# A change to a kernel

A Trainium2 kernel in raw Bass. Each change is traced through the code before it is run; then its result is given, and at the end why.

## The inputs

From the reference program:

~~~python
kernel_name = 'mk_vit_tower_postln_d1_tok_img256_r4_991035'
~~~

The reference program's inputs, by name, type and shape:

~~~text
x: float32 [16, 3, 128, 128]
L0_tok_conv_w: float32 [64, 3, 16, 16]
L0_tok_conv_b: float32 [64]
L0_tok_ln_w: float32 [64]
L0_tok_ln_b: float32 [64]
L0_tok_qkv_w: float32 [192, 64]
L0_tok_qkv_b: float32 [192]
L0_tok_proj_w: float32 [64, 64]
L0_tok_proj_b: float32 [64]
L0_tok_ff_w1: float32 [256, 64]
L0_tok_ff_b1: float32 [256]
L0_tok_ff_w2: float32 [64, 256]
L0_tok_ff_b2: float32 [64]
L0_attn_Wq: float32 [64, 64]
L0_attn_bq: float32 [64]
L0_attn_Wk: float32 [64, 64]
L0_attn_bk: float32 [64]
L0_attn_Wv: float32 [64, 64]
L0_attn_bv: float32 [64]
L0_attn_beta: float32 [2]
L0_ffn_ln1_w: float32 [64]
L0_ffn_ln2_w: float32 [64]
L0_ffn_wq: float32 [64, 64]
L0_ffn_wk: float32 [32, 64]
L0_ffn_wv: float32 [32, 64]
L0_ffn_wo: float32 [64, 64]
L0_ffn_router_w: float32 [8, 64]
L0_ffn_w1: float32 [8, 170, 64]
L0_ffn_w2: float32 [8, 64, 170]
L0_ffn_w3: float32 [8, 170, 64]
~~~

## The kernel

This version passes the check below. Parts that the changes do not touch are left out, as marked.

~~~python
import math
from contextlib import ExitStack
import concourse.bass as bass
from concourse import mybir
ALU = mybir.AluOpType
ACT = mybir.ActivationFunctionType
AX = mybir.AxisListType.X
F32 = mybir.dt.float32
F32R = mybir.dt.float32r
BF16 = mybir.dt.bfloat16
P = 128
B, C, IMG, PATCH = 16, 3, 128, 16
GRID = IMG // PATCH
N = GRID * GRID
D = 64
HALF = 64
COLS = B * N * D // P
HC = COLS // 2
KCH = C * PATCH * PATCH // P
W8 = B // 2
HEADS, HD = 8, 8
SLOTS = HEADS // 2
FF = 256
FH, FHD, FKV = 4, 16, 2
NE, HID = 8, 170
REST = HID - P
PER_REST = P // REST
RESTS = -(-NE // PER_REST)
CH = RESTS + NE
UPBUF = 3
def experts_of(chunk):
    if chunk < RESTS:
        return range(chunk * PER_REST, min((chunk + 1) * PER_REST, NE))
    return range(chunk - RESTS, chunk - RESTS + 1)
DOWN_AT = [D * n for n in range(CH + 1)]
EPS = 1e-5
EPS_RMS = 1e-6
XW = 2 * COLS + D
PAIR = 4 * HC
PACK_A = dict(ident=P, conv_b=1, centring=P, pos=N, ln_w=1, ln_b=1, ln2=1)
PACK_B = dict(ff1=FF, ff1_b=2, ff2=2 * D, ff2_b=1, wq=P, wk=P, wv=P, proj=P, bq=2, bk=1, bv=1, bp=1,
              slot_mask=SLOTS, group_mask=2)
PACK_C = dict(aq=P, ak=P, av=P, abq=1, abk=1, abv=D, beta=2, cosines=2 * N,
              fq=P, fq_turned=P, fk=P, fk_turned=P, fv=2 * FKV * FHD, fo=P, router=NE, rope_cos=N, rope_sin=N,
              causal=2 * N, fhead_mask=FH // 2, rank=NE, ln1=1, pick=2 * NE, pick_rest=2 * RESTS * PER_REST)
PACK_D = dict(up=2 * CH * P)
PACK_E = dict(down=DOWN_AT[CH])
def width(pack):
    return sum(pack.values())
def columns(pack, name):
    at = 0
    for key, n in pack.items():
        if key == name:
            return slice(at, at + n)
        at += n
    raise KeyError(name)
def build(nc, x0, x1, pack_a, pack_b, pack_c, pack_d, pack_e, out):
    with ExitStack() as ctx:
        def sb(name, shape, dt=F32):
            return ctx.enter_context(nc.sbuf_tensor(name, shape, dt))
        made = {}
        def sem(name):
            if name not in made:
                made[name] = ctx.enter_context(nc.semaphore(name))
            return made[name]
        idle_bf = sb("idle_bf", [P, 512], BF16)
        PS = ctx.enter_context(nc.psum_tensor("PS", [P, 8, 512], F32))
        A = sb("pack_a_sb", [P, width(PACK_A)])
        Bp = sb("pack_b_sb", [P, width(PACK_B)])
# ... lines 70 to 74 left out
        def a(name):
            return A[:, columns(PACK_A, name)]
        def b(name):
            return Bp[:, columns(PACK_B, name)]
        def c(name):
            return Cp[:, columns(PACK_C, name)]
# ... lines 81 to 85 left out
        kf = sb("kf", [P, COLS])
# ... lines 87 to 99 left out
        proj_bias = sb("proj_bias", [P, 1])
        h0 = sb("h0", [P, COLS])
        hidden = shared_f[:, :].rearrange("q (m s c) -> q m s c", m=2, s=2)
        f1 = sb("f1", [P, COLS])
# ... lines 104 to 107 left out
        q_groups = sb("q_groups", [P, W8, 2, N])
# ... lines 109 to 114 left out
        bias = sb("bias", [P, N])
# ... lines 116 to 161 left out
        CONSTS = (1.0, EPS, EPS_RMS, EPS_RMS * EPS, -1.0)
        def const(value):
            n = CONSTS.index(value)
            return consts[:, n:n + 1]
        def tiles(t):
            return t[:, :].rearrange("q (t d) -> q t d", d=D)
        def half(t, g):
            return t[:, g * HC:(g + 1) * HC]
        def vo_part(h2, p, g):
            return vo[HALF * h2:HALF * h2 + HALF, p, 4 * g:4 * g + 4, :, h2, 0:HD]
        def vo3_part(h2, p, g):
            return vo3[HALF * h2:HALF * h2 + HALF, p, 4 * g:4 * g + 4, :, h2, 0:FHD]
        SCORE_BANKS = (6, 2)
        TURNED_BANKS = ((1, 4), (3, 7))
        UP_BANKS = ((2, 6), (1, 3), (0, 5))
        DOWN_BANKS = (4, 7, 1, 3, 4, 7, 1, 3)
        REST_SPREAD_BANKS = (1, 3, 2, 6, 2, 6)
        LOGITS_BANK = 4
        ROUTED_BANK = 7
        SPREAD_BANKS = (0, 5, 0, 5, 2, 6, 2, 6)
        FINAL_BANKS = (0, 5)
        REST_BANKS = (4, 7)
        HIGH_AFTER = 1
        PARTS_AT = 5
        ROUTE_AT = 6
        ROUTE_TURN = 2 * CH - 2
        CENTRED_BANKS = (6, 7)
        QKV_BANKS = ((0, 1, 4), (6, 7, 5))
        FFN1_BANKS = (6, 1)
        block = ctx.enter_context(nc.Block())
        @block.sync
        def _(sp):
            for n in range(KCH // 2):
                sp.dma_start(x0_sb[:, n, :], x0[n]).then_inc(sem(f"x_loaded0_{n}"), 16)
            sp.dma_start(A[:, :], pack_a).then_inc(sem("pack_a_loaded"), 16)
            sp.dma_start(Bp[:, :], pack_b).then_inc(sem("pack_b_loaded"), 16)
            for n in range(KCH // 2):
                sp.dma_start(x1_sb[:, n, :], x1[n]).then_inc(sem(f"x_loaded1_{n}"), 16)
            sp.dma_start(up_w[:, :], pack_d).then_inc(sem("up_w_loaded"), 16)
            sp.dma_start(Cp[:, :], pack_c).then_inc(sem("pack_c_loaded"), 16)
            sp.dma_start(down_w[:, :], pack_e).then_inc(sem("down_w_loaded"), 16)
            rows = out.rearrange("(s u p) n d -> s (p n) u d", s=2, p=2)
            for g in range(2):
                sp.wait_ge(sem("out_normed"), g + 1)
                sp.dma_start(rows[0][:, 2 * g:2 * g + 2], tiles(out_sb).rearrange("q (u s) d -> q u s d", s=2)[:, 2 * g:2 * g + 2, 0])\
                    .then_inc(sem("stored"), 16)
            sp.wait_ge(sem("stored"), 64)
        @block.tensor
        def _(pe):
            mm, tp = nc.tensor.matmul, nc.tensor.transpose
            ident = a("ident")
            def stay_awake(n, bank, cols=512):
                for _ in range(n):
                    mm(PS[:, bank, 0:cols], idle_bf[:, 0:P], idle_bf[:, 0:cols], start=True, stop=True)
            def conv_products(g, n):
                pe.wait_ge(sem(f"x_loaded{g}_{n}"), 16)
                piece = x1_sb if g else x0_sb
                for k in range(2):
                    for s in range(2):
                        m = mm(PS[HALF * s:HALF * s + HALF, 4 + g, 0:HC], x0_sb[:, n, PAIR + k * D:PAIR + (k + 1) * D],
                               piece[:, n, (2 * k + s) * HC:(2 * k + s + 1) * HC],
                               start=(n == 0 and k == 0), stop=(n == KCH // 2 - 1 and k == 1))
                if n == KCH // 2 - 1:
                    m.then_inc(sem(f"conv_summed{g}"), 1)
            def centre_embedding(g):
                pe.wait_ge(sem(f"emb_ready{g}"), 1)
                for u in (2 * g, 2 * g + 1):
                    t = mm(PS[:, CENTRED_BANKS[g], (u % 2) * P:(u % 2 + 1) * P], emb[:, u * P:(u + 1) * P], a("centring"),
                           start=True, stop=True)
                t.then_inc(sem("emb_centred"), 1)
            def turn_embedding(g):
                pe.wait_ge(sem("ln0_normed"), g + 1)
                for u in (2 * g, 2 * g + 1):
                    t = tp(PS[:, 4 + g, (u % 2) * P:(u % 2 + 1) * P], normed[:, u * P:(u + 1) * P], ident)
                t.then_inc(sem("emb_turned"), 1)
            def ffn_up(name, src, u_banks, g):
                pe.wait_ge(sem(name + "_in"), g + 1)
                for m in range(2):
                    for s in range(2):
                        r = slice(HALF * s, HALF * s + HALF)
                        t = mm(PS[:, u_banks[g] + s, m * HC:(m + 1) * HC], b("ff1")[r, m * P:(m + 1) * P],
                               src[r, g * HC:(g + 1) * HC], start=True, stop=True)
                t.then_inc(sem(name + "_up"), 1)
            def ffn_down(name, g, bank):
                for m in range(2):
                    pe.wait_ge(sem(name + "_gelu"), 2 * g + m + 1)
                    for s in range(2):
                        r = slice(HALF * s, HALF * s + HALF)
                        t = mm(PS[r, bank, 0:HC], b("ff2")[:, m * D:(m + 1) * D],
                               hidden[:, m, s, g * HC:(g + 1) * HC], start=(m == 0), stop=(m == 1))
                t.then_inc(sem(name + "_down"), 1)
            def values(src, w, wide, bank, g):
                for u in (2 * g, 2 * g + 1):
                    at = (u % 2) * 2 * wide
                    t = mm(PS[:, bank, at:at + 2 * wide], src[:, u * P:(u + 1) * P], w, start=True, stop=True)
                return t
            def queries_keys_values1(g):
                q_bank, k_bank, v_bank = QKV_BANKS[g]
                pe.wait_ge(sem(f"f1_ready{g}"), 1)
                mm(PS[:, q_bank, 0:HC], b("wq"), half(f1, g), start=True, stop=True).then_inc(sem("q1_mm"), 1)
                mm(PS[:, k_bank, 0:HC], b("wk"), half(f1, g), start=True, stop=True).then_inc(sem("k1_mm"), 1)
                values(f1, b("wv"), D, v_bank, g).then_inc(sem("v1_mm"), 1)
            def scores1(w):
                if w % 4 == 0:
                    pe.wait_ge(sem("q1_act"), w // 4 + 1)
                    pe.wait_ge(sem("k1_act"), w // 4 + 1)
                    pe.wait_ge(sem("k1_dve"), 3 * (w // 4 + 1))
                if w >= 2:
                    pe.wait_ge(sem("att1_shifted"), w - 1)
                if w == 2:
                    pe.wait_ge(sem("q1_act"), 2)
                    pe.wait_ge(sem("kf_ready"), 2)
                for s in range(2):
                    r = slice(HALF * s, HALF * s + HALF)
                    t = mm(PS[:, SCORE_BANKS[w % 2] + s, 0:HC], q_groups[r, w].rearrange("q h n -> q (h n)"),
                           k_slots[r, w].rearrange("q h n -> q (h n)"), start=True, stop=True)
                t.then_inc(sem("att1_scores"), 1)
            def turn1(w):
                pe.wait_ge(sem("att1_shifted"), w + 1)
                if w >= 2:
                    pe.wait_ge(sem("att1_probs"), w - 1)
                for ch in range(4):
                    t = tp(PS[:, w % 2, ch * P:(ch + 1) * P], shifted[:, w % 2, ch * P:(ch + 1) * P], ident)
                t.then_inc(sem("att1_turned"), 1)
            def mix1(w):
                if w % 4 == 0:
                    pe.wait_ge(sem("v1_act"), w // 4 + 1)
                    pe.wait_ge(sem("v1_dve"), w // 4 + 1)
                pe.wait_ge(sem("att1_probs"), w + 1)
                wide = 2 * (HD + 1)
                for s in range(2):
                    r = slice(HALF * s, HALF * s + HALF)
                    for ch in range(4):
                        at = ((w % 4) * 4 + ch) * wide
                        col = (2 * s + ch % 2) * P + (ch // 2) * HALF
                        t = mm(PS[r, 4 + w // 4, at:at + wide], probs[:, w % 2, col:col + HALF],
                               vo[:, w % 2, (w // 2) * 2 + s, ch].rearrange("q e d -> q (e d)"), start=True, stop=True)
                t.then_inc(sem("att1_mixed"), 1)
            def mixed_to_features(name, bank, g):
                pe.wait_ge(sem(name + "_divided"), g + 1)
                for w in range(4 * g, 4 * g + 4):
                    for s in range(2):
                        r = slice(HALF * s, HALF * s + HALF)
                        t = mm(PS[r, bank, (w % 4) * N:(w % 4 + 1) * N], on[r, w, :], ident[r, r], start=True, stop=True)
                t.then_inc(sem(name + "_back"), 1)
            def project1(g):
                pe.wait_ge(sem("att1_ready"), g + 1)
                mm(PS[:, 2 + g, 0:HC], b("proj"), half(attended, g),
                   start=True, stop=True).then_inc(sem("proj_mm"), 1)
            pe.wait_ge(sem("idle_made"), 1)
            stay_awake(7, 3)
            conv_products(0, 0)
            stay_awake(1, 3)
            conv_products(0, 1)
            stay_awake(1, 3)
            conv_products(0, 2)
            stay_awake(2, 3, 256)
            pe.wait_ge(sem("pack_a_loaded"), 16)
            centre_embedding(0)
            stay_awake(1, 3)
            conv_products(1, 0)
            pe.wait_ge(sem("pack_b_loaded"), 16)
            mm(PS[:, 2, 0:1], b("proj"), b("bv"), start=True, stop=True).then_inc(sem("proj_bv"), 1)
            stay_awake(1, 3)
            conv_products(1, 1)
            turn_embedding(0)
            stay_awake(1, 3)
            conv_products(1, 2)
            ffn_up("ffn1", h0, (0, 2), 0)
            stay_awake(1, 3)
            centre_embedding(1)
            ffn_down("ffn1", 0, FFN1_BANKS[0])
            stay_awake(2, 3, 256)
            queries_keys_values1(0)
            stay_awake(1, 3)
            turn_embedding(1)
            stay_awake(1, 3)
            pe.wait_ge(sem("proj_bias_made"), 1)
            ffn_up("ffn1", h0, (0, 2), 1)
            pe.wait_ge(sem("vo_set"), 3)
            scores1(0)
            stay_awake(1, 1)
            ffn_down("ffn1", 1, FFN1_BANKS[1])
            scores1(1)
            turn1(0)
            queries_keys_values1(1)
            turn1(1)
            mix1(0)
            scores1(2)
            for w in range(3, W8):
                scores1(w)
                turn1(w - 1)
                mix1(w - 2)
            stay_awake(2, 6)
            turn1(W8 - 1)
            mix1(W8 - 2)
            mixed_to_features("att1", 0, 0)
            mix1(W8 - 1)
            project1(0)
            mixed_to_features("att1", 1, 1)
            stay_awake(1, 7)
            project1(1)
            ffn_up("ffn2", h2, (4, 0), 0)
            ffn_up("ffn2", h2, (4, 0), 1)
            for g in range(2):
                ffn_down("ffn2", g, 6 + g)
            def turn2(g):
                pe.wait_ge(sem("att2_shifted"), g + 1)
                for u in (2 * g, 2 * g + 1):
                    t = tp(PS[:, 4 * g + 1, (u % 2) * P:(u % 2 + 1) * P], s2_shift[:, u * P:(u + 1) * P], ident)
                t.then_inc(sem("att2_turned"), 1)
# ... lines 373 to 392 left out
            for g in range(2):
                values(h3, c("av"), D, 4 * g + 2, g).then_inc(sem("v2_mm"), 1)
            turn2(1)
            for g in range(2):
# ... lines 397 to 425 left out
            def scores3(g, hg):
                mm(PS[:, 4 * g + hg, :], ident_bf[:, :], causal_bf[:, :], start=True, stop=True, skip_group_check=True)
                pe.wait_ge(sem("q3_ready"), g + 1)
                pe.wait_ge(sem("k3_ready"), g + 1)
                for w in range(4 * g, 4 * g + 4):
                    for s in range(2):
                        rows = slice(HALF * s + 32 * hg, HALF * s + 32 * hg + 32)
                        t = mm(PS[HALF * s:HALF * s + HALF, 4 * g + hg, (w % 4) * P:(w % 4 + 1) * P],
                               q3[rows, w * N:(w + 1) * N], k3_heads[rows, w].rearrange("q h n -> q (h n)"),
                               start=False, stop=True, skip_group_check=True)
                t.then_inc(sem("att3_scores"), 1)
            def turn3(i):
                if i >= 2:
                    pe.wait_ge(sem("att3_probs"), i - 1)
                pe.wait_ge(sem("att3_shifted"), i + 1)
                for n in range(4):
                    t = tp(PS[:, 2 + 4 * (i % 2), n * P:(n + 1) * P], shifted[:, i % 2, n * P:(n + 1) * P], ident)
                t.then_inc(sem("att3_turned"), 1)
# ... lines 444 to 457 left out
            def open3(g):
                mm(PS[:, 4 * g, 0:HC], ident, half(h4, g), start=True, stop=True, skip_group_check=True)
            pe.wait_ge(sem("masks_made"), 2)
            def values3(g):
                values(h4f, c("fv"), FKV * FHD, 3 + 4 * g, g).then_inc(sem("v3_mm"), 1)
            def output3(g):
                pe.wait_ge(sem("att3_ready"), g + 1)
                for u in (2 * g, 2 * g + 1):
                    t = mm(PS[:, 4 * g, (u % 2) * P:(u % 2 + 1) * P], attended3[:, u * P:(u + 1) * P], c("fo"),
                           start=False, stop=True, skip_group_check=True)
                t.then_inc(sem("fo_mm"), 1)
            def parts_to_features(g):
                pe.wait_ge(sem("parts_ready"), g + 1)
                for s in range(2):
                    for u in (2 * g, 2 * g + 1):
                        t = tp(PS[:, TURNED_BANKS[s][g], (u % 2) * P:(u % 2 + 1) * P], parts[:, 2 * u + s].rearrange("q l d -> q (l d)"), ident)
                t.then_inc(sem("parts_turned"), 1)
# ... lines 475 to 496 left out
            def router_products():
                pe.wait_ge(sem("router_made"), 3)
                for t8 in range(8):
                    u, s = t8 // 2, t8 % 2
                    t = mm(PS[:, LOGITS_BANK, t8 * 2 * NE:(t8 + 1) * 2 * NE], xf[:, u // 2, s, (u % 2) * P:(u % 2 + 1) * P],
                           router_parts[:, :, :].rearrange("q l e -> q (l e)"), start=True, stop=True)
                t.then_inc(sem("logits_mm"), 1)
            def routes_to_rows():
                pe.wait_ge(sem("route_split"), 1)
                for u in range(4):
                    t = mm(PS[:, ROUTED_BANK, u * P:(u + 1) * P],
                           route_parts[:, u].rearrange("q c l k -> q (c l k)"), ident,
                           start=True, stop=True)
                t.then_inc(sem("routes_turned"), 1)
            def half_ready(g):
                pe.wait_ge(sem("xf_ready0"), g + 1)
                pe.wait_ge(sem("xf_ready1"), g + 1)
            pe.wait_ge(sem("up_split"), 2)
            half_ready(0)
            for n in range(2 * CH):
# ... lines 517 to 530 left out
                for v in range(2):
                    at = (2 * ch + v) * P
                    up = PS[:, UP_BANKS[n % UPBUF][v], :]
                    mm(up, up_hi[:, at:at + P], moving, start=True, stop=False)
                    mm(up, up_lo[:, at:at + P], moving, start=False, stop=True).then_inc(sem("up_mm"), 1)
            def expert_down(e, bank, tok):
                pe.wait_ge(sem("hh_ready"), CH + RESTS + e + 1)
                ch = RESTS + e
                for s in range(2):
                    t = mm(PS[HALF * s:HALF * s + HALF, bank, tok], down_w[:, DOWN_AT[ch]:DOWN_AT[ch] + D], hh[:, ch, s, tok],
                           start=True, stop=True)
                t.then_inc(sem("down_mm"), 1)
            def rests_down(g):
                pe.wait_ge(sem("expert_weighted"), 5 + g)
                tok = slice(g * HC, (g + 1) * HC)
                for ch in range(RESTS):
                    for s in range(2):
                        t = mm(PS[HALF * s:HALF * s + HALF, REST_BANKS[g], tok], down_w[:, DOWN_AT[ch]:DOWN_AT[ch] + D], hh[:, ch, s, tok],
                               start=(ch == 0), stop=(ch == RESTS - 1))
                t.then_inc(sem("rest_mm"), 1)
            def spread_routes(e):
                rows = slice(4 * NE * (e % 4), 4 * NE * (e % 4 + 1))
                mm(PS[:, SPREAD_BANKS[e], :], pick[rows, e, :], route_rows[rows, :], start=True, stop=True)\
                    .then_inc(sem("routes_spread"), 1)
            def spread_rests(t, group):
                rows = slice(4 * NE * group, 4 * NE * (group + 1))
                mm(PS[0:PER_REST * REST, REST_SPREAD_BANKS[t], :], pick_rest[rows, t, :], route_rows[rows, :], start=True, stop=True)\
                    .then_inc(sem("rests_spread"), 1)
            def open_final(g):
                pe.wait_ge(sem("h45_centred"), g + 1)
                mm(PS[:, FINAL_BANKS[g], 0:HC], ident, half(h45, g), start=True, stop=True, skip_group_check=True)
            def turn_into_final(src, g):
                for u in (2 * g, 2 * g + 1):
                    t = mm(PS[:, FINAL_BANKS[g], (u % 2) * P:(u % 2 + 1) * P], src[:, u * P:(u + 1) * P], ident,
                           start=False, stop=True, skip_group_check=True)
                return t
# ... lines 567 to 615 left out
        def _(act):
            f = nc.scalar.activation
            def bring_table(func):
                f(table_use[:, :], const(1.0), func)
            def roots(name, dst, factor, eps):
                for g in range(2):
                    act.wait_ge(sem(name + "_sq_sum"), g + 1)
                    f(dst[:, 4 * g:4 * g + 4], sq_sums[:, 4 * g:4 * g + 4], ACT.Sqrt, scale=factor, bias=const(eps))\
                        .then_inc(sem(name + "_std"), 1)
            def squares_of(name, ready, count, src):
                for g in range(2):
                    act.wait_ge(sem(ready), count[g])
                    f(half(squares, g), half(src, g), ACT.Square).then_inc(sem(name + "_squared"), 1)
            def gelus(name, u_banks, g):
                act.wait_ge(sem(name + "_up"), g + 1)
                for m in range(2):
                    f(hidden[:, m, :, g * HC:(g + 1) * HC],
                      PS[:, u_banks[g]:u_banks[g] + 2, m * HC:(m + 1) * HC],
                      ACT.Gelu_apprx_tanh, bias=b("ff1_b")[:, m:m + 1]).then_inc(sem(name + "_gelu"), 1)
            act.wait_ge(sem("consts_made"), 1)
            bring_table(ACT.Sqrt)
            def squares0(g):
                act.wait_ge(sem("emb_centred"), g + 1)
                f(half(squares, g), PS[:, CENTRED_BANKS[g], 0:HC], ACT.Square).then_inc(sem("ln0_squared"), 1)
            act.wait_ge(sem("pack_a_loaded"), 16)
            act.wait_ge(sem("conv_summed0"), 1)
            f(half(emb, 0), PS[:, 4, 0:HC], ACT.Identity, bias=a("conv_b")).then_inc(sem("emb_ready0"), 1)
            squares0(0)
            act.wait_ge(sem("ln0_sq_sum"), 1)
            f(std[:, 0:4], sq_sums[:, 0:4], ACT.Sqrt, scale=1.0 / D, bias=const(EPS)).then_inc(sem("ln0_std"), 1)
            bring_table(ACT.Gelu_apprx_tanh)
            act.wait_ge(sem("pack_b_loaded"), 16)
            gelus("ffn1", (0, 2), 0)
            squares0(1)
            act.wait_ge(sem("ffn1_down"), 1)
            f(half(f1, 0), PS[:, FFN1_BANKS[0], 0:HC], ACT.Identity, bias=b("ff2_b")).then_inc(sem("f1_ready0"), 1)
            def queries1(g):
                act.wait_ge(sem("q1_mm"), g + 1)
                for h in range(2):
                    t = f(q_groups[:, 4 * g:4 * g + 4, h, :], PS[:, QKV_BANKS[g][0], 0:HC].rearrange("q (w n) -> q w n", n=N), ACT.Identity,
                          scale=b("group_mask")[:, h:h + 1], bias=b("bq")[:, h:h + 1])
                t.then_inc(sem("q1_act"), 1)
            def last_slot1(g):
                act.wait_ge(sem("kf_ready"), g + 1)
                f(k_slots[:, 4 * g:4 * g + 4, SLOTS - 1, :], half(kf, g).rearrange("q (w n) -> q w n", n=N), ACT.Copy,
                  scale=b("slot_mask")[:, SLOTS - 1:SLOTS]).then_inc(sem("k1_act"), 1)
            def values1(g):
                act.wait_ge(sem("v1_mm"), g + 1)
                src = PS[HALF:P, 4 + g, 0:HC].rearrange("q (t c e d) -> q t c e d", t=4, c=4, e=2)
                for h2_ in range(2):
                    t = f(vo_part(h2_, 1, g), src[:, :, :, h2_, :], ACT.Copy)
                t.then_inc(sem("v1_act"), 1)
            queries1(0)
            last_slot1(0)
            act.wait_ge(sem("vo_set"), 3)
            values1(0)
            gelus("ffn1", (0, 2), 1)
            bring_table(ACT.Exp)
            scale1 = float(HD) ** -0.5
            for w in range(W8):
                act.wait_ge(sem("att1_turned"), w + 1)
                if w >= 2:
                    act.wait_ge(sem("att1_mixed"), w - 1)
                f(probs[:, w % 2, :], PS[:, w % 2, :], ACT.Exp, scale=scale1).then_inc(sem("att1_probs"), 1)
                if w == 0:
# ... lines 681 to 683 left out
                if w == 2:
                    values1(1)
            for g in range(2):
                act.wait_ge(sem("att1_back"), g + 1)
# ... lines 688 to 718 left out
            def values3(g):
                act.wait_ge(sem("v3_mm"), g + 1)
                for h2_ in range(2):
                    for p in range(2):
                        src = PS[HALF * p:HALF * (p + 1), 3 + 4 * g, 0:P].rearrange(
                            "q (t c d) -> q t c d", t=4, c=FKV)
                        t = f(vo3_part(h2_, p, g), src, ACT.Copy)
                t.then_inc(sem("v3_ready"), 1)
            def probabilities3(i):
                act.wait_ge(sem("att3_turned"), i + 1)
                if i >= 2:
                    act.wait_ge(sem("att3_mixed"), i - 1)
                f(probs[:, i % 2, :], PS[:, 2 + 4 * (i % 2), :], ACT.Exp, scale=scale3).then_inc(sem("att3_probs"), 1)
            def attended_copy3(g):
                act.wait_ge(sem("att3_back"), g + 1)
                f(half(attended3, g), PS[:, 3 + 4 * g, 0:HC], ACT.Copy).then_inc(sem("att3_ready"), 1)
            def squares3(g):
                act.wait_ge(sem("fo_mm"), g + 1)
                f(half(squares, g), PS[:, 4 * g, 0:HC], ACT.Square, scale=float(D) ** -0.5).then_inc(sem("rms2_squared"), 1)
            def high_part(g):
                act.wait_ge(sem("rms2_normed"), g + 1)
                f(parts[:, 4 * g:4 * g + 4, 0, :].bitcast(F32R), tiles(h5n)[:, 4 * g:4 * g + 4], ACT.Copy)\
                    .then_inc(sem("high_ready"), 1)
            def turned_copy(g):
                act.wait_ge(sem("parts_turned"), g + 1)
                f(xf[:, g, 1, :], PS[:, TURNED_BANKS[1][g], 0:HC], ACT.Copy).then_inc(sem("xf_ready1"), 1)
# ... lines 745 to 794 left out
        def _(pool):
# ... lines 796 to 812 left out
            pool.wait_ge(sem("ln0_sq_sum"), 2)
            g_.tensor_scalar(std[:, 4:8], sq_sums[:, 4:8], 1.0 / D, EPS, ALU.mult, ALU.add).then_inc(sem("ln0_above"), 1)
            pool.wait_ge(sem("ln0_above"), 1)
            g_.tensor_tensor(rstd[:, 4:8], std[:, 4:8], minus_half[:, 4:8], ALU.pow).then_inc(sem("ln0_rstd"), 1)
            pool.wait_ge(sem("pack_a_loaded"), 16)
            pool.wait_ge(sem("pack_c_loaded"), 16)
            g_.tensor_scalar(router_s[:, :], c("router"), a("ln2"), None, ALU.mult).then_inc(sem("router_made"), 1)
            pool.wait_ge(sem("router_made"), 1)
            g_.tensor_copy(router_parts[:, 0], router_s[:, :]).then_inc(sem("router_made"), 1)
# ... lines 822 to 827 left out
            for g in range(2):
                pool.wait_ge(sem("rope_q"), g + 1)
                g_.tensor_tensor(half(q3, g), half(rope[:, 2], g), half(rope[:, 3], g), ALU.add).then_inc(sem("q3_ready"), 1)
            for g in range(2):
                at = slice(4 * g, 4 * g + 4)
                pool.wait_ge(sem("rms2_sq_sum"), g + 1)
                g_.tensor_scalar(std_rms[:, at], sq_sums[:, at], EPS_RMS, None, ALU.add).then_inc(sem("rms2_above"), 1)
                pool.wait_ge(sem("rms2_above"), g + 1)
                g_.tensor_tensor(rstd_rms[:, at], std_rms[:, at], minus_half[:, at], ALU.pow).then_inc(sem("rms2_rstd"), 1)
            g_.tensor_copy(pick_rest[:, :, :].rearrange("k t (n j) -> k (t n) j", n=PER_REST),
                           c("pick_rest").unsqueeze(2).to_broadcast([P, 2 * RESTS * PER_REST, REST]))
# ... lines 839 to 841 left out
            def pair(dst, x0, x1, op):
                return g_.tensor_tensor(small[dst][:, :, :], small[x0][:, :, :], x1, op)
            def spread(name):
                return few[name][:, :].unsqueeze(2).to_broadcast([P, 8, NE])
# ... lines 846 to 868 left out
        def _(ve):
            v = nc.vector
            def block_sums(name, w, n):
                v.reduce_sum(means[:, 0:n], w.rearrange("q (n d) -> q n d", d=D), AX).then_inc(sem(name + "_sum"), 1)
            def less_means(name, w, n):
                blocks = w.rearrange("q (n d) -> q n d", d=D)
                ve.wait_ge(sem(name + "_sum"), 1)
                return v.scalar_tensor_tensor(out=blocks, in0=means[:, 0:n].unsqueeze(2).to_broadcast([P, n, D]),
                                              scalar=-1.0 / D, in1=blocks, op0=ALU.mult, op1=ALU.add)
            def centre(name, w, n):
                block_sums(name, w, n)
                return less_means(name, w, n)
            def sum_squares(name, g):
                ve.wait_ge(sem(name + "_squared"), g + 1)
                v.reduce_sum(sq_sums[:, 4 * g:4 * g + 4], tiles(squares)[:, 4 * g:4 * g + 4], AX)\
                    .then_inc(sem(name + "_sq_sum"), 1)
            def invert(name, g, dst, src):
                ts = slice(4 * g, 4 * g + 4)
                ve.wait_ge(sem(name + "_std"), g + 1)
                v.reciprocal(dst[:, ts], src[:, ts]).then_inc(sem(name + "_rstd"), 1)
            def scale(name, g, dst, src, by):
                ts = slice(4 * g, 4 * g + 4)
                ve.wait_ge(sem(name + "_rstd"), g + 1)
                return v.tensor_tensor(tiles(dst)[:, ts], tiles(src)[:, ts], by[:, ts].unsqueeze(2).to_broadcast([P, 4, D]),
                                       ALU.mult)
            def normalised0(g):
                ts = slice(4 * g, 4 * g + 4)
                ve.wait_ge(sem("ln0_rstd"), g + 1)
                v.tensor_tensor(tiles(normed)[:, ts], PS[:, CENTRED_BANKS[g], 0:HC].rearrange("q (t d) -> q t d", d=D),
                                rstd[:, ts].unsqueeze(2).to_broadcast([P, 4, D]), ALU.mult).then_inc(sem("ln0_normed"), 1)
            def place0(g):
                ve.wait_ge(sem("emb_turned"), g + 1)
                v.scalar_tensor_tensor(out=half(h0, g).rearrange("q (w n) -> q w n", n=N),
                                       in0=PS[:, 4 + g, 0:HC].rearrange("q (w n) -> q w n", n=N), scalar=a("ln_w"),
                                       in1=pos_b[:, :].unsqueeze(1).to_broadcast([P, W8 // 2, N]),
                                       op0=ALU.mult, op1=ALU.add).then_inc(sem("ffn1_in"), 1)
            def centre_values2():
                centre("av", c("av"), 2).then_inc(sem("v2_centred"), 1)
                ve.wait_ge(sem("v2_centred"), 1)
                centre("abv", c("abv"), 1).then_inc(sem("v2_centred"), 1)
            def make_bias():
                v.tensor_scalar(q2_bias[:, :], c("abq"), float(D) ** -0.5, None, ALU.mult)
                v.tensor_scalar(bias[:, :], c("cosines")[:, N:2 * N], c("beta")[:, 1:2], None, ALU.mult)\
                    .then_inc(sem("bias_made"), 1)
                ve.wait_ge(sem("bias_made"), 1)
                v.scalar_tensor_tensor(out=bias[:, :], in0=c("cosines")[:, 0:N], scalar=c("beta")[:, 0:1], in1=bias[:, :],
                                       op0=ALU.mult, op1=ALU.add).then_inc(sem("bias_made"), 1)
            def keys1(g):
                ve.wait_ge(sem("k1_mm"), g + 1)
                v.tensor_scalar(half(kf, g), PS[:, QKV_BANKS[g][1], 0:HC], b("bk"), None, ALU.add).then_inc(sem("kf_ready"), 1)
            def first_slots1(g, slots):
                ve.wait_ge(sem("kf_ready"), g + 1)
                for h in slots:
                    t = v.tensor_scalar(k_slots[:, 4 * g:4 * g + 4, h, :], half(kf, g).rearrange("q (w n) -> q w n", n=N),
                                        b("slot_mask")[:, h:h + 1], None, ALU.mult)
                t.then_inc(sem("k1_dve"), len(slots))
            def values1(g):
                ve.wait_ge(sem("v1_mm"), g + 1)
                src = PS[0:HALF, 4 + g, 0:HC].rearrange("q (t c e d) -> q t c e d", t=4, c=4, e=2)
                for h2_ in range(2):
                    t = v.tensor_copy(vo_part(h2_, 0, g), src[:, :, :, h2_, :])
                t.then_inc(sem("v1_dve"), 1)
            def shift(name, rows, n):
                ve.wait_ge(sem(name + "_scores"), n + 1)
                if n >= 2:
                    ve.wait_ge(sem(name + "_turned"), n - 1)
                tops = top[:, n % 2, :].rearrange("q (b h) -> q b h", b=2)
                v.reduce_max(tops, rows, AX).then_inc(sem(name + "_top"), 1)
                ve.wait_ge(sem(name + "_top"), n + 1)
                v.tensor_tensor(shifted[:, n % 2, :].rearrange("q (b h n) -> q b h n", b=2, n=N), rows,
                                tops.unsqueeze(3).to_broadcast([P, 2, 4, N]), ALU.subtract)\
                    .then_inc(sem(name + "_shifted"), 1)
            def divide(name, bank, g, heads, size):
                ve.wait_ge(sem(name + "_mixed"), (4 if name == "att1" else 2) * (g + 1))
                mix = PS[:, bank, 0:4 * heads * (size + 1)].rearrange("q (w h d) -> q w h d", w=4, h=heads)
                rec = r1[:, 4 * g:4 * g + 4, 0:heads]
                v.reciprocal(rec, mix[:, :, :, size]).then_inc(sem(name + "_recip"), 1)
                ve.wait_ge(sem(name + "_recip"), g + 1)
                v.tensor_tensor(on[:, 4 * g:4 * g + 4, :].rearrange("q w (h d) -> q w h d", h=heads), mix[:, :, :, 0:size],
                                rec.unsqueeze(3).to_broadcast([P, 4, heads, size]), ALU.mult)\
                    .then_inc(sem(name + "_divided"), 1)
            ve.wait_ge(sem("pack_a_loaded"), 16)
            v.tensor_scalar(pos_b[:, :], a("pos"), a("ln_b"), None, ALU.add).then_inc(sem("pos_b_made"), 1)
            sum_squares("ln0", 0)
            ve.wait_ge(sem("pack_b_loaded"), 16)
            ve.wait_ge(sem("proj_bv"), 1)
            v.tensor_tensor(proj_bias[:, :], PS[:, 2, 0:1], b("bp"), ALU.add).then_inc(sem("proj_bias_made"), 1)
            invert("ln0", 0, rstd, std)
            normalised0(0)
            ve.wait_ge(sem("pos_b_made"), 1)
            place0(0)
            ve.wait_ge(sem("conv_summed1"), 1)
            v.tensor_scalar(half(emb, 1), PS[:, 5, 0:HC], a("conv_b"), None, ALU.add).then_inc(sem("emb_ready1"), 1)
            sum_squares("ln0", 1)
            normalised0(1)
            keys1(0)
            place0(1)
            first_slots1(0, range(3))
            for w in range(W8):
                bank = SCORE_BANKS[w % 2]
                shift("att1", PS[:, bank:bank + 2, 0:HC].rearrange("q b (h n) -> q b h n", n=N), w)
                if w == 0:
                    ve.wait_ge(sem("vo_set"), 3)
                    values1(0)
                    ve.wait_ge(sem("ffn1_down"), 2)
                    v.tensor_scalar(half(f1, 1), PS[:, FFN1_BANKS[1], 0:HC], b("ff2_b"), None, ALU.add).then_inc(sem("f1_ready1"), 1)
                if w == 1:
                    keys1(1)
                    first_slots1(1, range(1))
                if w == 2:
                    first_slots1(1, range(1, 3))
                if w == 3:
                    values1(1)
                if w == 4:
                    ve.wait_ge(sem("pack_c_loaded"), 16)
                    centre_values2()
                if w == 5:
# ... lines 986 to 988 left out
            ve.wait_ge(sem("up_w_loaded"), 16)
            v.tensor_scalar(up_hi[:, :], up_w[:, :], a("ln2"), None, ALU.mult).then_inc(sem("up_high"), 1)
            divide("att1", 5, 1, HEADS, HD)
            ve.wait_ge(sem("proj_bias_made"), 1)
            ve.wait_ge(sem("up_high"), 1)
            for g in range(2):
                ve.wait_ge(sem("proj_mm"), g + 1)
                v.scalar_tensor_tensor(out=half(h2, g), in0=PS[:, 2 + g, 0:HC], scalar=proj_bias[:, 0:1],
                                       in1=half(h0, g), op0=ALU.add, op1=ALU.add).then_inc(sem("ffn2_in"), 1)
                up = slice(g * CH * P, (g + 1) * CH * P)
                v.scalar_tensor_tensor(out=up_lo[:, up], in0=up_w[:, up], scalar=a("ln2"), in1=up_hi[:, up].bitcast(F32),
# ... lines 1000 to 1003 left out
            for g in range(2):
                ve.wait_ge(sem("ffn2_down"), g + 1)
                v.scalar_tensor_tensor(out=half(h3, g), in0=PS[:, 6 + g, 0:HC], scalar=b("ff2_b"),
                                       in1=half(h2, g), op0=ALU.add, op1=ALU.add).then_inc(sem("h3_ready"), 1)
            for g in range(2):
                ve.wait_ge(sem("k2_mm"), g + 1)
                v.tensor_scalar(half(k2, g), PS[:, 4 * g + 1, 0:HC], c("abk"), None, ALU.add).then_inc(sem("k2_dve"), 1)
            for g in range(2):
                ts = slice(4 * g, 4 * g + 4)
# ... lines 1013 to 1018 left out
            for g in range(2):
                ve.wait_ge(sem("v2_mm"), g + 1)
                v.tensor_tensor(v2[:, 4 * g:4 * g + 4, 0:D], PS[:, 4 * g + 2, 0:HC].rearrange("q (t d) -> q t d", d=D),
                                c("abv").unsqueeze(1).to_broadcast([P, 4, D]), ALU.add).then_inc(sem("v2_ready"), 1)
            less_means("down", down_w[:, :], DOWN_AT[CH] // D).then_inc(sem("down_centred"), 1)
            for g in range(2):
# ... lines 1025 to 1033 left out
            for g in range(2):
                ve.wait_ge(sem("h3_turned"), g + 1)
                ve.wait_ge(sem("o2_ready"), g + 1)
                v.tensor_tensor(half(sum2, g), PS[:, 4 * g + 3, 0:HC], half(o2, g), ALU.add).then_inc(sem("ln1_in"), 1)
            for g in range(2):
                sum_squares("ln1", g)
# ... lines 1040 to 1048 left out
            for g in range(2):
                cols = slice(g * HC, (g + 1) * HC)
                for n in range(4):
# ... lines 1052 to 1056 left out
                    if n == 1:
                        t.then_inc(sem("rope_k"), 1)
                        ve.wait_ge(sem("rope_k"), g + 1)
                        v.tensor_tensor(half(kr, g), rope[:, 0, cols], rope[:, 1, cols], ALU.add).then_inc(sem("kr_ready"), 1)
                t.then_inc(sem("rope_q"), 1)
            def shift3(i):
                g, hg = i // 2, i % 2
                shift("att3", PS[:, 4 * g + hg, :].rearrange("q (b h n) -> q b h n", b=2, n=N), i)
            def normalised(g):
                ts = slice(4 * g, 4 * g + 4)
                ve.wait_ge(sem("rms2_rstd"), g + 1)
                v.tensor_tensor(tiles(h5n)[:, ts], PS[:, 4 * g, 0:HC].rearrange("q (t d) -> q t d", d=D),
                                rstd_rms[:, ts].unsqueeze(2).to_broadcast([P, 4, D]), ALU.mult).then_inc(sem("rms2_normed"), 1)
            def low_part(g):
                ts = slice(4 * g, 4 * g + 4)
                ve.wait_ge(sem("high_ready"), g + 1)
                v.tensor_tensor(parts[:, ts, 1, :], tiles(h5n)[:, ts], parts[:, ts, 0, :], ALU.subtract)\
                    .then_inc(sem("parts_ready"), 1)
            def turned_copy(g):
                ve.wait_ge(sem("parts_turned"), g + 1)
                v.tensor_copy(xf[:, g, 0, :], PS[:, TURNED_BANKS[0][g], 0:HC]).then_inc(sem("xf_ready0"), 1)
            def residual(g):
                v.tensor_tensor(half(h45, g), PS[:, 4 * g, 0:HC], half(h4, g), ALU.add).then_inc(sem("h45_ready"), 1)
            shift3(0)
            shift3(1)
# ... lines 1082 to 1091 left out
            def spread(name):
                return few[name][:, :].unsqueeze(2).to_broadcast([P, 8, NE])
# ... lines 1094 to 1098 left out
            def top_of(dst, src):
                return v.reduce_max(few[dst][:, :], small[src][:, :, :], AX)
            def sum_of(dst, src):
                return v.reduce_sum(few[dst][:, :], small[src][:, :, :], AX)
            for n in range(2 * CH):
# ... lines 1104 to 1152 left out
                if n == ROUTE_AT + 10:
                    ve.wait_ge(routed, 11)
                    v.scalar_tensor_tensor(out=few["total_eps"][:, :], in0=few["sum"][:, :], scalar=1e-9, in1=few["total"][:, :],
                                           op0=ALU.mult, op1=ALU.add).then_inc(routed, 1)
                    ve.wait_ge(routed, 12)
                    v.reciprocal(few["rtotal"][:, :], few["total_eps"][:, :]).then_inc(routed, 1)
# ... lines 1159 to 1162 left out
                if n in (ROUTE_AT + 13, ROUTE_AT + 14):
# ... lines 1164 to 1166 left out
                    v.scalar_tensor_tensor(out=tiles(h45)[:, ts], in0=means[:, ts].unsqueeze(2).to_broadcast([P, 4, D]),
                                           scalar=-1.0 / D, in1=tiles(h45)[:, ts], op0=ALU.mult, op1=ALU.add).then_inc(sem("h45_centred"), 1)
            def weight_rest(t):
                used = REST * len(experts_of(t // 2))
                ve.wait_ge(sem("rests_spread"), t + 1)
                v.tensor_tensor(hh[0:used, t // 2, t % 2, :], PS[0:used, REST_SPREAD_BANKS[t], :], hh[0:used, t // 2, t % 2, :], ALU.mult)\
                    .then_inc(sem("rest_weighted"), 1)
# ... lines 1174 to 1207 left out
def layouts(np, t):
    def w(name):
        return np.asarray(t[name])
    def both(m):
        return np.concatenate([m, m], axis=0)
    def diag(m):
        n = m.shape[1]
        z = np.zeros((P, 2 * n), np.float32)
        z[:D, :n] = m
        z[D:, n:] = m
        return z
    def col(vec):
        return both(vec.reshape(D, 1))
    def row(vec):
        return np.broadcast_to(vec.reshape(1, -1), (P, vec.size))
    def pack(names, parts):
        assert {k: v.shape[1] for k, v in parts.items()} == names, \
            {k: v.shape for k, v in parts.items() if v.shape[1] != names.get(k)}
        return np.ascontiguousarray(np.concatenate([parts[k] for k in names], axis=1))
# ... lines 1227 to 1239 left out
    pack_b = pack(PACK_B, dict(
        ff1=both(w("L0_tok_ff_w1").T), ff1_b=w("L0_tok_ff_b1").reshape(2, P).T,
        ff2=w("L0_tok_ff_w2").T.reshape(2, P, D).transpose(1, 0, 2).reshape(P, 2 * D), ff2_b=col(w("L0_tok_ff_b2")),
        wq=diag(qkv[0:D].T), wk=diag(qkv[D:2 * D].T), wv=diag(qkv[2 * D:].T), proj=diag(w("L0_tok_proj_w").T),
        bq=np.where(feature // HD // SLOTS == np.arange(2)[None, :], col(qkv_b[0:D]), np.float32(0)), bk=col(qkv_b[D:2 * D]), bv=col(qkv_b[2 * D:]), bp=col(w("L0_tok_proj_b")),
        slot_mask=(feature // HD % SLOTS == np.arange(SLOTS)[None, :]).astype(np.float32),
# ... lines 1246 to 1256 left out
    wq = w("L0_ffn_wq").reshape(FH, FHD, D)
    wk = w("L0_ffn_wk").reshape(FKV, FHD, D)[[h // (FH // FKV) for h in range(FH)]]
    spread_row, rest_col = np.arange(P)[:, None], np.arange(2 * RESTS * PER_REST)[None, :]
    causal = np.where(n[:, None] >= n[None, :], 0.0, -1e30).astype(np.float32)
    pack_c = pack(PACK_C, dict(
# ... lines 1262 to 1267 left out
        rope_cos=both(np.tile(cos, (FH, 1))), rope_sin=both(np.tile(sign * sin, (FH, 1))),
        causal=both(np.tile(causal, (1, 2))),
# ... lines 1270 to 1287 left out
def kernel(**inputs):
# ... lines 1289 to 1293 left out
    for name, arr in layouts(np, inputs).items():
        arrays[name + "_dram"] = arr
        args.append(nc.dram_tensor(name + "_dram", arr.shape, mybir.dt.from_np(arr.dtype), kind="ExternalInput").ap())
    args.append(nc.dram_tensor("out_dram", (B, N, D), F32, kind="ExternalOutput").ap())
# ... lines 1298 to 1301 left out
~~~

## The check

Each version is built for the chip and then run in the instruction-level simulator with its race detector on. The run must end, and the outputs must be finite and agree with the reference within bounds. A version can fail by a data race, a semaphore race, a deadlock, NaN or inf, wrong values, a read of memory that it has not written, or a refusal by the build. The simulator fills memory that was never written with NaN and refuses most reads of bytes that still belong to an earlier tile.

## Change 1, to the kernel above

~~~diff
--- before.py
+++ after.py
@@ -186,7 +186,7 @@
         ROUTE_AT = 6
         ROUTE_TURN = 2 * CH - 2
         CENTRED_BANKS = (6, 7)
-        QKV_BANKS = ((0, 1, 4), (6, 7, 5))
+        QKV_AT = (((0, 0), (1, 0), (4, 0)), ((1, 0), (5, HC), (5, 0)))
         FFN1_BANKS = (6, 1)
         block = ctx.enter_context(nc.Block())
         @block.sync
@@ -194,9 +194,9 @@
             for n in range(KCH // 2):
                 sp.dma_start(x0_sb[:, n, :], x0[n]).then_inc(sem(f"x_loaded0_{n}"), 16)
             sp.dma_start(A[:, :], pack_a).then_inc(sem("pack_a_loaded"), 16)
-            sp.dma_start(Bp[:, :], pack_b).then_inc(sem("pack_b_loaded"), 16)
             for n in range(KCH // 2):
                 sp.dma_start(x1_sb[:, n, :], x1[n]).then_inc(sem(f"x_loaded1_{n}"), 16)
+            sp.dma_start(Bp[:, :], pack_b).then_inc(sem("pack_b_loaded"), 16)
             sp.dma_start(up_w[:, :], pack_d).then_inc(sem("up_w_loaded"), 16)
             sp.dma_start(Cp[:, :], pack_c).then_inc(sem("pack_c_loaded"), 16)
             sp.dma_start(down_w[:, :], pack_e).then_inc(sem("down_w_loaded"), 16)
@@ -255,12 +255,13 @@
                     at = (u % 2) * 2 * wide
                     t = mm(PS[:, bank, at:at + 2 * wide], src[:, u * P:(u + 1) * P], w, start=True, stop=True)
                 return t
-            def queries_keys_values1(g):
-                q_bank, k_bank, v_bank = QKV_BANKS[g]
+            def queries_keys1(g):
+                (q_bank, q_at), (k_bank, k_at), _ = QKV_AT[g]
                 pe.wait_ge(sem(f"f1_ready{g}"), 1)
-                mm(PS[:, q_bank, 0:HC], b("wq"), half(f1, g), start=True, stop=True).then_inc(sem("q1_mm"), 1)
-                mm(PS[:, k_bank, 0:HC], b("wk"), half(f1, g), start=True, stop=True).then_inc(sem("k1_mm"), 1)
-                values(f1, b("wv"), D, v_bank, g).then_inc(sem("v1_mm"), 1)
+                mm(PS[:, q_bank, q_at:q_at + HC], b("wq"), half(f1, g), start=True, stop=True).then_inc(sem("q1_mm"), 1)
+                mm(PS[:, k_bank, k_at:k_at + HC], b("wk"), half(f1, g), start=True, stop=True).then_inc(sem("k1_mm"), 1)
+            def values1(g):
+                values(f1, b("wv"), D, 4 + g, g).then_inc(sem("v1_mm"), 1)
             def scores1(w):
                 if w % 4 == 0:
                     pe.wait_ge(sem("q1_act"), w // 4 + 1)
@@ -268,9 +269,6 @@
                     pe.wait_ge(sem("k1_dve"), 3 * (w // 4 + 1))
                 if w >= 2:
                     pe.wait_ge(sem("att1_shifted"), w - 1)
-                if w == 2:
-                    pe.wait_ge(sem("q1_act"), 2)
-                    pe.wait_ge(sem("kf_ready"), 2)
                 for s in range(2):
                     r = slice(HALF * s, HALF * s + HALF)
                     t = mm(PS[:, SCORE_BANKS[w % 2] + s, 0:HC], q_groups[r, w].rearrange("q h n -> q (h n)"),
@@ -278,6 +276,8 @@
                 t.then_inc(sem("att1_scores"), 1)
             def turn1(w):
                 pe.wait_ge(sem("att1_shifted"), w + 1)
+                if w == 1:
+                    pe.wait_ge(sem("q1_act"), 2)
                 if w >= 2:
                     pe.wait_ge(sem("att1_probs"), w - 1)
                 for ch in range(4):
@@ -318,41 +318,36 @@
             stay_awake(2, 3, 256)
             pe.wait_ge(sem("pack_a_loaded"), 16)
             centre_embedding(0)
-            stay_awake(1, 3)
             conv_products(1, 0)
+            conv_products(1, 1)
+            turn_embedding(0)
+            conv_products(1, 2)
             pe.wait_ge(sem("pack_b_loaded"), 16)
             mm(PS[:, 2, 0:1], b("proj"), b("bv"), start=True, stop=True).then_inc(sem("proj_bv"), 1)
+            ffn_up("ffn1", h0, (0, 2), 0)
+            centre_embedding(1)
+            stay_awake(1, 3, 256)
+            ffn_down("ffn1", 0, FFN1_BANKS[0])
             stay_awake(1, 3)
-            conv_products(1, 1)
-            turn_embedding(0)
-            stay_awake(1, 3)
-            conv_products(1, 2)
-            ffn_up("ffn1", h0, (0, 2), 0)
-            stay_awake(1, 3)
-            centre_embedding(1)
-            ffn_down("ffn1", 0, FFN1_BANKS[0])
-            stay_awake(2, 3, 256)
-            queries_keys_values1(0)
-            stay_awake(1, 3)
+            queries_keys1(0)
             turn_embedding(1)
-            stay_awake(1, 3)
+            values1(0)
             pe.wait_ge(sem("proj_bias_made"), 1)
             ffn_up("ffn1", h0, (0, 2), 1)
             pe.wait_ge(sem("vo_set"), 3)
             scores1(0)
-            stay_awake(1, 1)
             ffn_down("ffn1", 1, FFN1_BANKS[1])
             scores1(1)
             turn1(0)
-            queries_keys_values1(1)
+            scores1(2)
+            queries_keys1(1)
+            values1(1)
+            mix1(0)
             turn1(1)
-            mix1(0)
-            scores1(2)
             for w in range(3, W8):
                 scores1(w)
                 turn1(w - 1)
                 mix1(w - 2)
-            stay_awake(2, 6)
             turn1(W8 - 1)
             mix1(W8 - 2)
             mixed_to_features("att1", 0, 0)
@@ -626,9 +621,11 @@
                 for g in range(2):
                     act.wait_ge(sem(ready), count[g])
                     f(half(squares, g), half(src, g), ACT.Square).then_inc(sem(name + "_squared"), 1)
-            def gelus(name, u_banks, g):
+            def gelus(name, u_banks, g, between=None):
                 act.wait_ge(sem(name + "_up"), g + 1)
                 for m in range(2):
+                    if m == 1 and between:
+                        between()
                     f(hidden[:, m, :, g * HC:(g + 1) * HC],
                       PS[:, u_banks[g]:u_banks[g] + 2, m * HC:(m + 1) * HC],
                       ACT.Gelu_apprx_tanh, bias=b("ff1_b")[:, m:m + 1]).then_inc(sem(name + "_gelu"), 1)
@@ -645,14 +642,13 @@
             f(std[:, 0:4], sq_sums[:, 0:4], ACT.Sqrt, scale=1.0 / D, bias=const(EPS)).then_inc(sem("ln0_std"), 1)
             bring_table(ACT.Gelu_apprx_tanh)
             act.wait_ge(sem("pack_b_loaded"), 16)
-            gelus("ffn1", (0, 2), 0)
-            squares0(1)
+            gelus("ffn1", (0, 2), 0, lambda: squares0(1))
             act.wait_ge(sem("ffn1_down"), 1)
             f(half(f1, 0), PS[:, FFN1_BANKS[0], 0:HC], ACT.Identity, bias=b("ff2_b")).then_inc(sem("f1_ready0"), 1)
             def queries1(g):
                 act.wait_ge(sem("q1_mm"), g + 1)
                 for h in range(2):
-                    t = f(q_groups[:, 4 * g:4 * g + 4, h, :], PS[:, QKV_BANKS[g][0], 0:HC].rearrange("q (w n) -> q w n", n=N), ACT.Identity,
+                    t = f(q_groups[:, 4 * g:4 * g + 4, h, :], PS[:, QKV_AT[g][0][0], 0:HC].rearrange("q (w n) -> q w n", n=N), ACT.Identity,
                           scale=b("group_mask")[:, h:h + 1], bias=b("bq")[:, h:h + 1])
                 t.then_inc(sem("q1_act"), 1)
             def last_slot1(g):
@@ -671,6 +667,8 @@
             values1(0)
             gelus("ffn1", (0, 2), 1)
             bring_table(ACT.Exp)
+            act.wait_ge(sem("ffn1_down"), 2)
+            f(half(f1, 1), PS[:, FFN1_BANKS[1], 0:HC], ACT.Identity, bias=b("ff2_b")).then_inc(sem("f1_ready1"), 1)
             scale1 = float(HD) ** -0.5
             for w in range(W8):
                 act.wait_ge(sem("att1_turned"), w + 1)
@@ -915,7 +913,8 @@
                                        op0=ALU.mult, op1=ALU.add).then_inc(sem("bias_made"), 1)
             def keys1(g):
                 ve.wait_ge(sem("k1_mm"), g + 1)
-                v.tensor_scalar(half(kf, g), PS[:, QKV_BANKS[g][1], 0:HC], b("bk"), None, ALU.add).then_inc(sem("kf_ready"), 1)
+                bank, at = QKV_AT[g][1]
+                v.tensor_scalar(half(kf, g), PS[:, bank, at:at + HC], b("bk"), None, ALU.add).then_inc(sem("kf_ready"), 1)
             def first_slots1(g, slots):
                 ve.wait_ge(sem("kf_ready"), g + 1)
                 for h in slots:
@@ -950,9 +949,6 @@
             ve.wait_ge(sem("pack_a_loaded"), 16)
             v.tensor_scalar(pos_b[:, :], a("pos"), a("ln_b"), None, ALU.add).then_inc(sem("pos_b_made"), 1)
             sum_squares("ln0", 0)
-            ve.wait_ge(sem("pack_b_loaded"), 16)
-            ve.wait_ge(sem("proj_bv"), 1)
-            v.tensor_tensor(proj_bias[:, :], PS[:, 2, 0:1], b("bp"), ALU.add).then_inc(sem("proj_bias_made"), 1)
             invert("ln0", 0, rstd, std)
             normalised0(0)
             ve.wait_ge(sem("pos_b_made"), 1)
@@ -960,6 +956,9 @@
             ve.wait_ge(sem("conv_summed1"), 1)
             v.tensor_scalar(half(emb, 1), PS[:, 5, 0:HC], a("conv_b"), None, ALU.add).then_inc(sem("emb_ready1"), 1)
             sum_squares("ln0", 1)
+            ve.wait_ge(sem("pack_b_loaded"), 16)
+            ve.wait_ge(sem("proj_bv"), 1)
+            v.tensor_tensor(proj_bias[:, :], PS[:, 2, 0:1], b("bp"), ALU.add).then_inc(sem("proj_bias_made"), 1)
             normalised0(1)
             keys1(0)
             place0(1)
@@ -970,13 +969,9 @@
                 if w == 0:
                     ve.wait_ge(sem("vo_set"), 3)
                     values1(0)
-                    ve.wait_ge(sem("ffn1_down"), 2)
-                    v.tensor_scalar(half(f1, 1), PS[:, FFN1_BANKS[1], 0:HC], b("ff2_b"), None, ALU.add).then_inc(sem("f1_ready1"), 1)
-                if w == 1:
+                if w == 2:
                     keys1(1)
-                    first_slots1(1, range(1))
-                if w == 2:
-                    first_slots1(1, range(1, 3))
+                    first_slots1(1, range(3))
                 if w == 3:
                     values1(1)
                 if w == 4:
~~~

### Trace

1. The diff in order.
 - `QKV_AT` replaces `QKV_BANKS`. Group 0 stays q 0, k 1, v 4. Group 1 becomes q bank 1, k bank 5 from column `HC`, v bank 5 from column 0.
 - The `pack_b` load moves behind the three x1 loads.
 - On PE, q/k are split from v, and `scores1(2)` loses its waits on `q1_act` 2 and `kf_ready` 2. `turn1(1)` gains `q1_act` 2.
 - The PE order changes and idle products on banks 3, 1 and 6 go.
 - `gelus` runs `squares0(1)` between its halves.
 - `f1` group 1 moves from Vector to Scalar.
 - `keys1` takes a bank and an offset.
 - The `proj_bias` add moves later, and `keys1(1)` with all three first slots goes to w == 2.

2. Sizes: COLS = 16*64*64/128 = 512, so HC = 256. Group 1 k occupies bank 5 columns 256:512 and v occupies 0:256. Each product fits one 2 KiB bank, and no bytes overlap.

3. Does the later `pack_b` load leave a reader uncovered? PE waits `pack_b_loaded` 16 before `b("proj")`, and ffn1 comes after. Scalar still waits before the first `gelus`. On Vector the wait now stands after `sum_squares("ln0", 1)`. The steps before it use `pos_b`, `rstd`, `a("ln_w")` and `a("conv_b")` from pack A, and `keys1(0)` comes after. Closed.

4. Can the `proj_bv` move stop the front end? PE issues conv(1,0), conv(1,1), turn(0), conv(1,2), `proj_bv`, ffn_up(0), centre(1). Vector reaches `place0(0)` after turn(0), then `conv_summed1`, then sets `emb_ready1`. PE centre(1) needs that and gives `emb_centred` 2. Scalar needs `ffn1_up` 1 and `emb_centred` 2, both issued by PE before `ffn_down`, so `squares0(1)` runs between gelu 1 and 2. Vector then sees `ln0_squared` 2, and `proj_bv` is already issued. No cycle. Bank 2 is overwritten by ffn_up group 1 only after `proj_bias_made` 1.

5. Bank reuse in group 0.
 - q and k rewrite banks 0 and 1 after `f1_ready0`, which Scalar gives after both gelus have read them.
 - v writes bank 4 after PE has waited `ffn1_in` 1, given by `place0(0)`, the last reader there.
 - `scores1(0)` writes 6 and 7. `k1_dve` 3 follows `normalised0(1)`, which read bank 7, and `q1_act` 1 follows the Scalar reads of banks 6 and 7.
 - `ffn_down(1)` writes bank 1 after `k1_dve` 3, so `keys1(0)` has read it.

6. Is `scores1(2)` safe without its two waits? They guarded q and k of group 1 in banks 6 and 7, which have moved. The previous scores in 6 and 7 are covered by `att1_shifted` 1.

7. Does q group 1 in bank 1 have cover? Its previous content is the ffn1 down product, read by Scalar for `f1_ready1`, which PE waits. The next writer is `turn1(1)`, which waits `q1_act` 2. The Scalar body at w == 0 is partly left out; with `queries1(1)` there, its increment needs only `q1_mm` 2, issued before `turn1(1)`.

8. Loop progress. The Vector queue does shift 0, values1(0), shift 1, shift 2, then `keys1(1)`. Shift 2 needs `att1_scores` 3 and `att1_turned` 1, both issued by PE before `queries_keys1(1)`. `keys1(1)` needs `k1_mm` 2, which needs `f1_ready1` from Scalar before its exp loop, which needs `ffn1_down` 2. All stand earlier. `k1_dve` goes 3 to 6 at w == 2, as `scores1(4)` requires. `v1_dve` 2 at w == 3 precedes `mix1(4)`. No deadlock appears in the printed part.

9. What about bank 5 in group 1? PE issues
 `mm(PS[:, k_bank, k_at:k_at + HC], ...).then_inc(sem("k1_mm"), 1)` into bank 5 columns 256:512, and next `values1(1)`, whose `values(f1, b("wv"), D, 4 + g, g)` makes two products into bank 5 columns 0:256 over all partitions. `values1` on PE contains no wait. Vector has `ve.wait_ge(sem("k1_mm"), g + 1)` and then reads `PS[:, bank, at:at + HC]`, bank 5, all partitions. Is there an order between that read and the v products? From PE to Vector the last wait is `k1_mm` 2, given before v. The `att1_scores` 3 seen in shift 2 is earlier still. From Vector to PE, `kf_ready` 2 was waited only by `scores1(2)`, and that line is removed; the first later PE wait that covers it is `k1_dve` 6 in `scores1(4)`, far behind v.

10. Does disjointness by columns save it? The Trainium skill's PSUM page says that two engines may not access one bank and 32-partition quadrant together, a TensorE write against a VectorE read at disjoint columns included, and that it raises PSUM_COLLISION instead of stalling. Both accesses cover all four quadrants. Before the change k sat in bank 7 and v in bank 5, so the pair did not exist.

11. Could timing hide it? Vector has shift 1 and shift 2 to do, so v may often finish before `keys1(1)`. That is duration, not a semaphore, and if Vector reaches the wait early, its read starts exactly as v is issued. A detector that only looks at actual overlap or at bytes could miss it.

12. Other readers of bank 5: `values1(1)` on Scalar reads partitions 64:128 and on Vector 0:64, separate quadrants, after `v1_mm` 2. Scalar's last slot reads `kf` in SBUF. `mix1(4)` writes bank 5 columns from 0, up to 288 by w = 7, after `v1_act` 2, `v1_dve` 2 and `k1_dve` 6, so it is ordered behind `keys1(1)`.

13. Weighing. The one open place is the unordered PE write of v group 1 against the Vector read of k group 1 in bank 5. Values would be right on bytes and nothing hangs, so the forecast is a PSUM bank conflict reported as a data race. The remaining doubt is whether the schedule or the byte-disjoint columns hide it.

Verdict before the run: it fails with a data race (chance of passing: 24 in 100).

### Result

The version failed with a data race.

~~~text
PsumBankConflict: PSUM bank conflict (core 0): DVE READ(PS) and the earlier PE WRITE(PS) both use PSUM bank 5, partitions 0-31, and nothing orders them: the earlier instruction is PE instruction #80 and engine DVE is only synchronized with PE instructions through #78.
Prior Instruction I-177 :  PE Matmult out=[dt.float32@PS_set+2688:[[4096, 128], [1, 128]]] in=[dt.float32@pack_b_sb_set+643:[[910, 128], [1, 128]], dt.float32@f1_set+384:[[512, 128], [1, 128]]] start_tensor_calc=True stop_tensor_calc=True tile_size=(128, 128) tile_position=(0, 0)  update:S[v1_mm]++1
Current Instruction I-1177 : DVE TensorScalarPtr wait:S[k1_mm]>=2 out=[dt.float32@kf_set+256:[[512, 128], [1, 256]]] in=[dt.float32@PS_set+2816:[[4096, 128], [1, 256]], dt.float32@pack_b_sb_set+901:[[910, 128], [1, 1]]] op0=AluOpType.add reverse0=False op1=AluOpType.bypass reverse1=False apply_transpose=False is_tensor_scalar_addr=False is_scalar_tensor_tensor=False is_tensor_tensor_scan=False negate_second_output=False  update:S[kf_ready]++1
~~~

## Trying a fix

Step 9 found it. Prior I-177, PE #80, is the second v product of group 1 (offset 2688, bank 5 column 128). Current I-1177 is `keys1(1)` reading offset 2816, column 256. Its `k_mm` wait, `S[k1_mm]>=2`, covers PE only through #78.

~~~diff
--- before.py
+++ after.py
@@ -262,4 +262,6 @@
                 mm(PS[:, k_bank, k_at:k_at + HC], b("wk"), half(f1, g), start=True, stop=True).then_inc(sem("k1_mm"), 1)
             def values1(g):
+                if g == 1:
+                    pe.wait_ge(sem("kf_ready"), 2)
                 values(f1, b("wv"), D, 4 + g, g).then_inc(sem("v1_mm"), 1)
             def scores1(w):
~~~

The v products of group 1 now follow Vector's read of k, and Scalar's later bank 5 read in `values1(1)` follows it through `v1_mm`. The new wait can finish: `keys1(1)` needs shift 2 and `k1_mm` 2, whose PE work precedes the wait. `kf_ready` ends at 2, so no later increment races. The left-out Scalar lines at w == 0 and a fault hidden by the first remain the risk. Chance of passing: 88 in 100.

The patched version passed the check.

The run confirms that the patched version passes the check; it was not run on a chip. The semaphore that the text before the patch calls `k_mm` is `k1_mm`. The added wait cures the fault: the v products of group 1 now follow the k read. It gives up their overlap with that read and also holds `mix1(0)` and `turn1(1)`, queued behind it. Issuing `values1(1)` after `turn1(1)` with the same wait would hold back less, but was not tried.

## Why change 1 failed

The deciding rule, bank and quadrant rather than address, is in the message and in the Trainium skill's PSUM page. The page adds that an overlap mostly gives the reader wrong data. Separate banks for k and v protected these lines before, not the removed `kf_ready` 2 wait. A chip would be harmed whenever the two accesses overlap in time; this version on a chip is not run.

The trace in hindsight. The forecast was right; steps 9 and 10 decided it.

Step 9 is false in "the first later PE wait that covers it is `k1_dve` 6": in `scores1(4)` the wait on `k1_act` 2 stands before it, and `last_slot1(1)` gives that only after `kf_ready` 2. The finding is unaffected.

Step 12 compared the two `values1(1)` reads only with each other. Scalar's read of partitions 64:128 also shares bank 5 with the all-partition read in `keys1(1)`. In the failing version their order likely comes from `last_slot1(1)` in left-out lines; in the patched version the new wait orders them through `v1_mm` 2. Step 7 likewise leans on left-out lines for `queries1(1)`.

The result settles the doubt in steps 11 and 13: disjoint columns and a likely gap in time did not hide the conflict.

To carry over. When a change puts two products into the same PSUM bank and quadrant, check that a semaphore orders the second product against the reader of the first, on either side, since disjoint columns do not separate a TensorE write from a VectorE read in the same bank and quadrant.
